# Flamingo-style cross-attention layer with quantized projections and ternary feed-forward weights

A Trainium2 kernel in raw Bass, and a series of changes to it. Each change is traced through the code, then its result is given.

The kernel runs 32 iterations (four batches of eight head groups), and each engine has its own program that walks the same numbered slots from `FIRST` to `PAST`; tables such as `RAMP_LOAD`, `X_AT` and `JOB_AT` say in which slot a step is queued. SP loads weight tiles into the three `raw` buffers, the vector, scalar and Pool engines center, scale and split them into high and low halves, and the tensor engine multiplies them with the quantized `xq` and the context, then forms scores and value products in PSUM banks. The next batch's rows are normalized, transposed and quantized in between, and background jobs prepare the output and ternary feed-forward weights in `raw[0]` and `raw[1]`. Named semaphores order the engines: `Queue.wait_ge` skips a wait already passed, and `job_tables` and `ring_tables` compute the counts and bank hand-overs when the kernel is built.

## The inputs

The reference program's inputs, by name, type and shape:

~~~text
x: float32 [4, 512, 512]
ctx_2048: float32 [4, 512, 512]
g_xattn: float32 [1]
g_ffn: float32 [1]
L0_xattn_ln_w: float32 [512]
L0_xattn_ln_b: float32 [512]
L0_xattn_wq: float32 [2048, 512]
L0_xattn_wq_scale: float32 []
L0_xattn_q_in_scale: float32 [512]
L0_xattn_wqx: float32 [2048, 512]
L0_xattn_wqx_scale: float32 []
L0_xattn_qx_in_scale: float32 [512]
L0_xattn_wk: float32 [1024, 512]
L0_xattn_wk_scale: float32 []
L0_xattn_k_in_scale: float32 [512]
L0_xattn_wv: float32 [1024, 512]
L0_xattn_wv_scale: float32 []
L0_xattn_v_in_scale: float32 [512]
L0_xattn_w_kv_x: float32 [2048, 512]
L0_xattn_qln_w: float32 [128]
L0_xattn_qln_b: float32 [128]
L0_xattn_kln_w: float32 [128]
L0_xattn_kln_b: float32 [128]
L0_xattn_qxln_w: float32 [128]
L0_xattn_qxln_b: float32 [128]
L0_xattn_kxln_w: float32 [128]
L0_xattn_kxln_b: float32 [128]
L0_xattn_wproj: float32 [512, 4096]
L0_xattn_proj_w_scale: float32 []
L0_xattn_proj_in_scale: float32 []
L0_xattn_proj_smooth: float32 [4096]
L0_ffn_w_gate_up: float32 [4096, 512]
L0_ffn_w_down: float32 [512, 2048]
~~~

## The kernel

This version passes the check below. Parts that the changes do not touch are left out, as marked.

~~~python
from contextlib import ExitStack
import concourse.bass as bass
from concourse import mybir
ALU = mybir.AluOpType
ACT = mybir.ActivationFunctionType
AX = mybir.AxisListType.X
F32 = mybir.dt.float32
F16 = mybir.dt.float16
BF16 = mybir.dt.bfloat16
U16 = mybir.dt.uint16
RMAX = bass.bass_isa.ReduceOp.max
EPS = 1e-5
MAGIC = 12582912.0
NB, S, DM, D, NG = 4, 512, 512, 128, 8
NT = NB * 4
NIT = NB * NG
SLOTS = 16
NSLOT = NIT * SLOTS
NHC = NIT * 4
VSCALE = 2.0 ** -14
PSCALE = 2.0 ** 11
HEAD_VEC = [0, 0, 1, 1, 2, 3]
HEAD_ORDER = [0, 4, 1, 5, 2, 3]
RATIO_OF = [0, 0, 1, 1, 2, 3]
FIRST, PAST = -26, NSLOT + 20
PVLAG = 9
PVS = ((0,), (1, 2), (3,), ())
GEMM_AT = 9
TILES = ((0, 0), (0, 1), (1, 0), (1, 1), (2, 0), (2, 1), (3, 0), (3, 1))
HEADS_AT = (10, 12, 14, 16, 18, 22)
FACTORS_AT = 6
TILE_LOAD = (-8, -4, -3, -1, -13, -12)
RAMP_LOAD = (-27, -26, -25, -20, -20, -19)
W0_AT = -22
PREP = {"mean": 2, "near": 3, "far": 4, "hi": 5, "lo": 6}
KV_AT = {"spread": 3, "whole": 4, "fac": 5}
KV_PREP = {"part": 2, "mid": 6, "hi": 7, "lo": 8}
STORE_W = 10
POOL_HI = 2
ACT_NORM = 2 * 4
WG_AT, CAT_AT, X2_AT = (444, 490), (474, 498), 507
RAMP = -4
OUT_AT = {"clip": 17, "field": 18, "step": 19, "add": 20, "sub": (21, 23), "store": 26}
JOBS_FROM, TERN_FROM = 92, 309
SCALE_AT = {"sum": 303, "whole": 308, "fac": 309}
FLAG_AT = {"sum": 306, "whole": 324, "fac": 325}
X_AT = {
    "load": (1, 2, 3, 4),
    "stats": (6, 8, 9, 10),
    "rstd": (10,),
    "norm": (13, 14, 15, 16),
    "turn": (19, 24, 35, 51),
    "ctx": (62, 63, 64, 65),
    "quant": tuple(range(62, 102)),
    "bound": (70, 72, 74, 76),
    "cxp": (82,),
    "cxs": (83,),
    "cxw": (84,),
    "cxf": (85,),
    "mid": (90, 92, 94, 96),
    "parts": (104, 104, 104, 104),
}
EARLY = (0, 8, 16, 24, 31)
SPLIT = (23, 29)
COLS = [(0, 256, 0), (256, 512, 1), (512, 640, 2), (640, 768, 3)]
def tiles_at(n, step=0):
    it, j = divmod(n - GEMM_AT + 2 * SLOTS, SLOTS)
    return [(it, *TILES[j // 2])] if j % 2 == step and 0 <= it < NIT else []
def heads_at(n):
    out = []
    for o in range(6):
        it, j = divmod(n - HEADS_AT[o] + SLOTS, SLOTS)
        if j == 0 and 0 <= it < NIT:
            out.append((it, o))
    return out
def place_of(it, t):
    return it * 6 + (t if it < 2 else (t + 2) % 6)
def load_slot(it, t):
    return RAMP_LOAD[t] if it == 1 else (it - 2) * SLOTS + TILE_LOAD[t]
def tiles_of(n, after):
    return [(it, t) for it in range(1, NG) for t in (4, 5, 0, 1, 2, 3) if load_slot(it, t) == n - after]
def prep_at(n, what):
    return [(it, t) for it, t in tiles_of(n, PREP[what]) if t < 4]
def kv_prep_at(n, what):
    return [(it, t) for it, t in tiles_of(n, KV_PREP[what]) if t >= 4]
def kv_at(n, what):
    return [it for it in range(1, NG) if n == load_slot(it, 4) + KV_AT[what]]
def x_steps(n, what):
    b, at = divmod(n, NG * SLOTS)
    if not 0 <= b < NB - 1:
        return []
    return [(b + 1, t) for t, when in enumerate(X_AT[what]) if when == at]
def out_at(n):
    hc, t = divmod(n - PVLAG, 4)
    return [hc] if 0 <= hc < NHC and t == 2 else []
def pairs_at(n, when):
    pair, j = divmod(n - when, 8)
    return [pair] if j == 0 and 0 <= pair < NHC // 2 else []
def stored(pairs, i):
    return 16 * ((pairs - i + 2) // 3)
SUMS = [("sum", "wgu", j, j) for j in range(32)] + [("sum", "wd", j, 32 + j) for j in range(16)]
SPLITS = [("split", "wp", j, j) for j in range(32)]
JOBS = [t for i in range(16) for t in SUMS[3 * i:3 * i + 3] + SPLITS[2 * i:2 * i + 2]]
JOBS += [("scale", None, 0, 0)]
JOBS += [("tern", "wgu", j, j) for j in range(32)] + [("tern", "wd", j, 32 + j) for j in range(16)]
K0 = 6 * NG
LAST_SPLIT = max(m for m, job in enumerate(JOBS) if job[0] == "split")
LAST_SUM = max(m for m, job in enumerate(JOBS) if job[0] == "sum")
def job_slots():
    scale = JOBS.index(("scale", None, 0, 0))
    at = {JOBS_FROM + m * 8 // 3: m for m in range(scale)}
    at.update({TERN_FROM + (m - scale) * 8 // 3: m for m in range(scale, len(JOBS))})
    at[JOBS_FROM - 4] = -1
    return at
JOB_AT = job_slots()
def job_tables():
    value, before = {}, {}
    count = {}
    store, summed = {}, {}
    def up(name, m):
        count[name] = count.get(name, 0) + (16 if name.startswith(("l_st", "raw")) else 1)
        value[name, m] = count[name]
    for k in range(K0):
        up(f"raw_ld{k % 3}", k)
    for m, (what, _, _, _) in enumerate(JOBS):
        i = (K0 + m) % 2
        before[m] = (store.get(i), summed.get(i))
        if what != "scale":
            up(f"raw_ld{i}", K0 + m)
        if what == "sum":
            up("l_sum", m)
        elif what == "tern":
            up("l_t1", m)
            up("l_t2", m)
            up(f"l_st{i}", m)
            store[i] = m
        elif what == "split":
            for name in ("l_hi", "l_lo", f"l_st{i}", "l_ab"):
                up(name, m)
            store[i] = summed[i] = m
    return value, before
JV, JB = job_tables()
def wait_b_n(q, tiles):
    q.wait_ge("b_n", min(tiles, ACT_NORM))
    q.wait_ge("b_na", tiles - ACT_NORM)
def ring_tables():
    order = []
    for n in range(FIRST, PAST):
        now = [("AB"[half], it * 4 + tt) for it, tt, half in tiles_at(n)]
        now += [("T", it * 6 + o) for it, o in heads_at(n)]
        now += [("X", 4 * b + kt) for b, kt in x_steps(n, "turn")]
        now += [("W", it) for it in kv_at(n, "whole")] + [("C", b) for b, _ in x_steps(n, "cxw")]
        now += [("S", 0)] * (n == SCALE_AT["whole"]) + [("F", 0)] * (n == FLAG_AT["whole"])
        order += [(n, use) for use in now]
    bank, older = {}, {}
    last = {k: ("X0", 0) for k in range(4)}
    long, short = [5, 6, 0, 1, 2, 3], [7]
    for n, use in order:
        if n >= RAMP:
            long = [k for k in long if k >= 5]
        turn = long if use[0] in "AB" else short
        k = turn.pop(0)
        turn.append(k)
        bank[use] = k
        if k in last:
            older[use] = last[k]
        last[k] = use
    return bank, older, [last[k] for k in range(4)]
BANK, OLDER, RAMP_LAST = ring_tables()
def xy_value(b, kt, v):
    return v * 4 + kt + 1 if b == 0 else 16 * b + 4 * kt + v + 1
def xq_value(b, v):
    return v + 1 if b == 0 else 4 + 8 * (b - 1) + 2 * v + 2
class Queue:
    def __init__(self, engine, name, sems):
        self.e, self.name, self.sems = engine, name, sems
        self.passed, self.links = {}, 0
    def wait_ge(self, sem, value):
        if value > self.passed.get(sem, 0):
            self.passed[sem] = value
            self.e.wait_ge(self.sems[sem], value)
    def done(self, instruction):
        self.links += 1
        instruction.then_inc(self.sems[self.name], 1)
        self.e.wait_ge(self.sems[self.name], self.links)
SEMS = (
    "const x_ld ctx_ld w_ld0 w_ld1 raw_ld0 raw_ld1 raw_ld2 w_st0 w_st1 cat_st0 cat_st1 cat_st2 l_st0 l_st1 "
    "wg_ld wd_ld wpl_ld cat_ld0 cat_ld1 x2_ld0 x2_ld1 o_st0 o_st1 "
    "pre_v pre_p pre_a pre_h pre_r pre_f pre_w const_ready x_mv x_rs x_n x_tr xy x_w x_q "
    "cx_pt cxp cxs cxw cxf cx_md cx_hi cx_lo wxp wxs wxw wxf wx_pt wm wc w_hi w_dn gf "
    "ga gb vh vx_lo a_st b_st a_rs b_rs a_n b_n b_na hd_tr y32 hd_hi hd_lo "
    "scores mx exp rc sc hi lo tr0 tr1 tr2 tr3 pv o_y o_c o_w o_q "
    "l_sum l_r l_ar l_sc l_t1 l_t2 l_hi l_lo l_ab l_fr l_fa flag "
    "id_b pj x1 f_mv f_rs h1b h1_tr h1t gu sl hh hx h2m hq m3 h2_tr hqt dn fin "
    "pe_own dve_own act_own pool_own sp_own"
).split()
def flamingo(nc, x, ctx, w4, wkv, lnp, insc, hln, smooth, scal, wp, wgu, wd, ident, out):
    ws = nc.dram_tensor("ws", (NG, 128, 8192), F16, kind="Internal").ap()
    catd = nc.dram_tensor("catd", (NB, 128, 32, S), F16, kind="Internal").ap()
    wpld = nc.dram_tensor("wpld", (128, 32, 512), F16, kind="Internal").ap()
    wgt = nc.dram_tensor("wgt", (128, 32, 512), BF16, kind="Internal").ap()
    wdt = nc.dram_tensor("wdt", (128, 16, 512), BF16, kind="Internal").ap()
    with ExitStack() as top:
        psum = top.enter_context(nc.psum_tensor("psum", [128, 8, 512], F32))
        def sbt(stack, name, shape, dt):
            return stack.enter_context(nc.sbuf_tensor(name, shape, dt))
# ... lines 207 to 276 left out
        SB = lambda n: psum[:, n % 4, :]
        OB = psum[:, 4, :]
        PJ = lambda T: psum[:, 2 if T == 1 else 0, :]
        TR = psum[:, 1, :].bitcast(BF16)
        DN = psum[:, 2, :]
        AB = [(psum[:, 3, :], psum[:, 4, :]), (psum[:, 5, :], psum[:, 6, :])]
        TR2 = psum[:, 7, :].bitcast(BF16)
        WBANK = lambda it: psum[:, BANK["W", it] if it else 4, 0:128]
        CBANK = lambda b: psum[:, BANK["C", b] if b else 4, 128:256]
        XBANK = lambda b, kt: psum[:, BANK["X", 4 * b + kt], :] if b > 0 else psum[:, kt, :]
        def out_place(hc):
            it, s = divmod(hc, 4)
            b, g = divmod(it, NG)
            return it, s, b, s // 2 * 16 + g * 2 + s % 2
        def pt_part(n):
            return pt[n // 4 % 2][:].rearrange("p u t s -> p (u t) s")[:, :, n % 4 * 128:(n % 4 + 1) * 128]
        s = {name: top.enter_context(nc.semaphore("s_" + name)) for name in SEMS}
# ... lines 294 to 302 left out
        def weights_over(q):
            q.wait_ge("gb", NIT * 4)
            q.wait_ge("cx_lo", NB * 4)
            q.wait_ge("l_ab", JV["l_ab", LAST_SPLIT])
            for m in (len(JOBS) - 2, len(JOBS) - 1):
                q.wait_ge(f"l_st{(K0 + m) % 2}", JV[f"l_st{(K0 + m) % 2}", m])
        def sp_program(handle):
            q = Queue(handle, "sp_own", s)
            e = q.e
            def load_x(b, t):
                q.wait_ge("cx_lo", 4 * b)
                e.dma_start(xt[:, t, :], x[b * S + t * 128:b * S + (t + 1) * 128, :]).then_inc(s["x_ld"], 16)
            def load_ctx(b, kt):
                q.wait_ge("x_tr", 4 * b + 4)
                e.dma_start(xt[:, kt, :], ctx[b][:, kt, :]).then_inc(s["ctx_ld"], 16)
            def load_raw(it, t):
                k = place_of(it, t)
                q.wait_ge("w_dn", k - 2)
                src = wkv[it][:, (t - 4) * 512:(t - 3) * 512] if t >= 4 else w4[it][:, t * 768:(t + 1) * 768]
                e.dma_start(raw[k % 3][:, 0:src.shape[1]], src).then_inc(s[f"raw_ld{k % 3}"], 16)
            def store_w(it, k):
                cols = slice(k * 1024, (k + 1) * 1024)
                q.wait_ge("w_dn", it * 6 + 6)
                e.dma_start(ws[it][:, cols], wbt[:, it % 2, cols]).then_inc(s[f"w_st{it % 2}"], 16)
            def load_w(it, k):
                cols = slice(k * 1024, (k + 1) * 1024)
                q.wait_ge("gb", (it - 1) * 4)
                q.wait_ge(f"w_st{it % 2}", 128 * (NG // 2))
                e.dma_start(wbt[:, it % 2, cols], ws[it % NG][:, cols]).then_inc(s[f"w_ld{it % 2}"], 16)
            def turn(n):
                q.wait_ge("hi", n + 1)
                q.wait_ge("lo", n + 1)
                q.wait_ge("pv", n // 4 - 1)
                e.dma_start_transpose(pt_part(n), pp[n % 4][:].rearrange("p u t -> p (u t)")).then_inc(s[f"tr{n % 4}"], 16)
            def load_job(m):
# ... lines 338 to 343 left out
                elif JOBS[m - 2][0] == "sum":
                    q.wait_ge("l_sum", JV["l_sum", m - 2])
                elif JOBS[m - 2][0] == "tern":
                    q.wait_ge("l_t2", JV["l_t2", m - 2])
                elif JOBS[m - 2][0] == "split":
                    q.wait_ge("l_ab", JV["l_ab", m - 2])
                e.dma_start(raw[k % 2][:, 0:512], late_src[src][:, j, :]).then_inc(s[f"raw_ld{k % 2}"], 16)
            def store_job(m):
                what, src, j, _ = JOBS[m]
                i = (K0 + m) % 2
                if what == "tern":
                    q.wait_ge("l_t2", JV["l_t2", m])
                    dst = wgt if src == "wgu" else wdt
                    e.dma_start(dst[:, j, :], raw[i][:, 512:768].bitcast(BF16)).then_inc(s[f"l_st{i}"], 16)
                elif what == "split":
                    q.wait_ge("l_lo", JV["l_lo", m])
                    e.dma_start(wpld[:, j], raw[i][:, 512:768].bitcast(F16)).then_inc(s[f"l_st{i}"], 16)
            def load_cat(u):
                b, h = divmod(u, 2)
                if u >= 2:
                    q.wait_ge("pj", 2 * (u - 2) + 2)
                for i in range(3):
                    q.wait_ge(f"cat_st{i}", stored((b + 1) * NG * 2, i))
                e.dma_start(cat[u % 2][:], catd[b][:, :, h * 256:(h + 1) * 256]).then_inc(s[f"cat_ld{u % 2}"], 16)
            def load_cat_part(u, k):
                q.wait_ge("gb", (NIT - 1 + u) * 4)
                for i in range(3):
                    q.wait_ge(f"cat_st{i}", stored(NG * 2, i))
                e.dma_start(cat[u][:, 4 * k:4 * k + 4, :], catd[0][:, 4 * k:4 * k + 4, u * 256:(u + 1) * 256]).then_inc(
                    s[f"cat_ld{u}"], 16)
            def load_x2(T):
                q.wait_ge("x1", T - 1)
                e.dma_start(xr2[T % 2], x[T * 128:(T + 1) * 128, :]).then_inc(s[f"x2_ld{T % 2}"], 16)
            def load_wg(c):
                q.wait_ge("gb", (NIT - NG * (c < 8)) * 4)
                for m in (len(JOBS) - 2, len(JOBS) - 1):
                    q.wait_ge(f"l_st{(K0 + m) % 2}", JV[f"l_st{(K0 + m) % 2}", m])
                e.dma_start(wgs[:, c // 4, c % 4 * 1024:(c % 4 + 1) * 1024].rearrange("p (c n) -> p c n", c=2),
                            wgt[:, 2 * c:2 * c + 2, :]).then_inc(s["wg_ld"], 16)
# ... lines 383 to 394 left out
            for n in range(FIRST, PAST):
# ... lines 396 to 423 left out
                for i in range(2):
# ... lines 425 to 428 left out
                    if n == X2_AT + i:
                        q.wait_ge("l_ab", JV["l_ab", LAST_SPLIT])
                        load_x2(i)
            weights_over(q)
# ... lines 433 to 446 left out
        def pe_program(handle):
            q = Queue(handle, "pe_own", s)
            e = q.e
            def read(kind, i):
# ... lines 451 to 457 left out
                elif kind == "X0":
                    q.wait_ge("xy", 16)
                elif kind == "X":
                    q.wait_ge("xy", 4 * i + 4)
                elif kind == "W":
                    q.wait_ge("wxf", i + 1)
# ... lines 464 to 467 left out
            def free_bank(use):
                if use in OLDER:
                    read(*OLDER[use])
            def w_whole(it):
                if it:
                    free_bank(("W", it))
                else:
                    q.wait_ge("cxf", 1)
                q.wait_ge("wxs", it + 1)
                e.matmul(WBANK(it), ones[:], spread[:], start=True, stop=True).then_inc(s["wxw"], 1)
            def c_whole(b):
                if b:
                    free_bank(("C", b))
                q.wait_ge("cxs", b + 1)
                e.matmul(CBANK(b), ones[:], spread[:], start=True, stop=True).then_inc(s["cxw"], 1)
            def scale_whole():
                free_bank(("S", 0))
                q.wait_ge("l_r", 1)
                e.matmul(psum[:, BANK["S", 0], 0:2], ones[:], wsc[:, 0:2], start=True, stop=True).then_inc(s["l_ar"], 1)
            def flag_whole():
                free_bank(("F", 0))
                q.wait_ge("l_fr", 1)
                e.matmul(psum[:, BANK["F", 0], 0:1], ones[:], lsum[:, 32:33], start=True,
                         stop=True).then_inc(s["l_fa"], 1)
            def x_turn(b, kt):
# ... lines 493 to 499 left out
                ins.then_inc(s["x_tr"], 1)
            def gemm(it, tt, part):
                b, i, n = it // NG, it % 2, it * 4 + tt
                xv = xq[b % 2][:].bitcast(F16)
# ... lines 504 to 512 left out
                if part < 3 and tt == 0:
                    q.wait_ge("x_q", xq_value(b, (0, 1, 3)[part]))
                if part == 3 and tt == 0:
                    q.wait_ge("cx_lo", 4 * b + 4)
# ... lines 517 to 546 left out
            def scores(n):
                it, sl_ = divmod(n, SLOTS)
                att, h, st = sl_ // 8, sl_ // 4 % 2, sl_ % 4
                i, jq, jk = it % 2, att * 2 + h, 4 + att
                q.wait_ge("hd_lo", it * 6 + max(HEAD_ORDER.index(jq), HEAD_ORDER.index(jk)) + 1)
                q.wait_ge("lo", n - 3)
                if n < 4:
# ... lines 554 to 571 left out
            def project(T, k0, k1):
                u = T // 2
                rows = cat[u % 2][:, :, T % 2 * 128:(T % 2 + 1) * 128]
                if k0 == 0:
# ... lines 576 to 578 left out
                    if T == 0:
                        q.wait_ge("l_hi", JV["l_hi", LAST_SPLIT])
                        q.wait_ge("flag", 1)
                        flag_value.append(e.value_load(flag[0:1, 0:1], min_val=0, max_val=1))
# ... lines 583 to 598 left out
            def gate_up(T, k):
# ... lines 600 to 607 left out
                ins.then_inc(s["gu"], 1)
            def turn_h2(T, half_):
                n = T * 2 + half_
                q.wait_ge("hq", n + 1)
# ... lines 612 to 685 left out
        def dve_program(handle):
            q = Queue(handle, "dve_own", s)
            e = q.e
            def factor(bank, whole, fac, kind, n):
                q.wait_ge(kind + "w", n + 1)
                q.done(e.tensor_reduce(whole, bank, AX, ALU.max))
                q.done(e.tensor_scalar(whole, whole, 1e-30, None, ALU.max))
                q.done(e.reciprocal(fac, whole))
                e.tensor_scalar(fac, fac, 1024.0, None, ALU.mult).then_inc(s[kind + "f"], 1)
            def ctx_part(b, kt):
                q.wait_ge("ctx_ld", 64 * (b + 1))
                q.wait_ge("cxp", b)
                e.tensor_reduce(cpt[:, kt:kt + 1], xt[:, kt, :], AX, ALU.max,
                                apply_absolute_value=True).then_inc(s["cx_pt"], 1)
            def ctx_max(b):
                q.wait_ge("cx_pt", 4 * b + 4)
                e.tensor_reduce(cmx[:, b, 0:1], cpt[:], AX, ALU.max, apply_absolute_value=True).then_inc(s["cxp"], 1)
            def ctx_factor(b):
                factor(CBANK(b), cmx[:, b, 1:2], cfa[:, b:b + 1], "cx", b)
            def ctx_lo(b, kt):
                q.wait_ge("cx_hi", 4 * b + kt + 1)
                e.tensor_tensor(ctxh[:, 1, kt, :], xt[:, kt, :], ctxh[:, 0, kt, :], ALU.subtract).then_inc(s["cx_lo"], 1)
            def head_sums(it, t):
                k = place_of(it, t)
                r, h = raw[k % 3], 2 if t >= 4 else 5
                src = r[:, 0:512].rearrange("p (k n) -> p k n", k=2)[:, :, 0:128] if t >= 4 else \
                    r[:, 0:640].rearrange("p (k n) -> p k n", k=5)
                q.wait_ge(f"raw_ld{k % 3}", JV[f"raw_ld{k % 3}", k])
                q.wait_ge("wc", k - 2)
                return e.tensor_reduce(wmean[:, k % 3, 0:h], src, AX, ALU.add)
            def head_means(it, t):
                k = place_of(it, t)
                q.done(head_sums(it, t))
                e.scalar_tensor_tensor(wmean[:, k % 3, :], wmean[:, k % 3, :], -1.0 / D, ratio[:, t, 0:5],
                                       ALU.mult, ALU.mult).then_inc(s["wm"], 1)
            def kv_part(it, t):
                head_sums(it, t).then_inc(s["wx_pt"], 1)
                last = e.tensor_reduce(wmx[:, it, t - 2:t - 1], raw[place_of(it, t) % 3][:, 0:512], AX, ALU.max,
                                       apply_absolute_value=True)
                if t == 5:
                    q.done(last)
                    e.tensor_tensor(wmx[:, it, 0:1], wmx[:, it, 2:3], wmx[:, it, 3:4], ALU.max).then_inc(s["wxp"], 1)
            def kv_factor(it):
                k = place_of(it, 4) % 3
                factor(WBANK(it), wmx[:, it, 1:2], wfa[:, it:it + 1], "wx", it)
                q.wait_ge("wxf", it + 1)
                q.wait_ge("wx_pt", 2 * it + 2)
                e.tensor_scalar(wmean[:, k:k + 2, 0:2], wmean[:, k:k + 2, 0:2], -1.0 / D, wfa[:, it:it + 1],
                                ALU.mult, ALU.mult).then_inc(s["wm"], 2)
            def x_stats(b, t):
                if t == 0:
                    q.wait_ge("x_ld", 64 * (b + 1))
                q.wait_ge("x_rs", b)
                q.done(e.bn_stats(xst[:, t, :], xt[:, t, :]))
                e.bn_aggr(xmv[:, t, :], xst[:, t, :]).then_inc(s["x_mv"], 1)
            def x_norm(b, t):
                q.wait_ge("x_rs", b + 1)
                e.tensor_scalar(xt[:, t, :], xt[:, t, :], xmv[:, t, 0:1], xr[:, t, 3:4],
                                ALU.subtract, ALU.mult).then_inc(s["x_n"], 1)
            def to_e4m3(src, tmp, dst):
                q.done(e.tensor_scalar(src, src, 448.0, -448.0, ALU.min, ALU.max))
                q.done(e.tensor_scalar(tmp.bitcast(U16), src.bitcast(U16), 0x7F80, None, ALU.bitwise_and))
                q.done(e.tensor_scalar(tmp, tmp, 24.0, 0.375, ALU.mult, ALU.max))
                q.done(e.tensor_tensor(src, src, tmp, ALU.add))
                return e.tensor_tensor(dst, src, tmp, ALU.subtract)
            def x_quant(b, k):
                part, step = divmod(k, 5)
                v, half_ = divmod(part, 2)
                src = xq[b % 2][:, v, half_ * 1024:(half_ + 1) * 1024]
                tmp, done = xtmp[:], s["x_w"]
                if step == 0:
                    q.wait_ge("xy", xy_value(b, 3, v))
                q.wait_ge("x_w", ((b - 1) * 8 + part) * 4 + step)
                if step == 0:
                    e.tensor_scalar(src, src, 448.0, -448.0, ALU.min, ALU.max).then_inc(done, 1)
                elif step == 1:
                    q.wait_ge("x_q", 4 + (b - 1) * 8 + part)
                    e.tensor_scalar(tmp.bitcast(U16), src.bitcast(U16), 0x7F80, None, ALU.bitwise_and).then_inc(done, 1)
                elif step == 2:
                    e.tensor_scalar(tmp, tmp, 24.0, 0.375, ALU.mult, ALU.max).then_inc(done, 1)
                elif step == 3:
                    e.tensor_tensor(src, src, tmp, ALU.add).then_inc(done, 1)
                else:
                    e.tensor_tensor(src.bitcast(F16), src, tmp, ALU.subtract).then_inc(s["x_q"], 1)
            def x_quant_first(v):
                q.wait_ge("xy", xy_value(0, 3, v))
                src = xq[0][:, v, :]
                tmp = pt[0][:, 0].rearrange("p t s -> p (t s)").bitcast(BF16)
                to_e4m3(src, tmp, src.bitcast(F16)).then_inc(s["x_q"], 1)
            def v_lo(it, tt):
                n, ix = it * 4 + tt, it % 3
                bank = psum[:, BANK["B", n], :]
                q.wait_ge("vh", n + 1)
                e.scalar_tensor_tensor(vv[ix][:, tt, 1], bank.rearrange("p (a b) -> p a b", a=2)[:, :, 128:256], VSCALE,
                                       vv[ix][:, tt, 0], ALU.mult, ALU.subtract).then_inc(s["vx_lo"], 1)
# ... lines 781 to 787 left out
            def stats_b(it, tt):
                n = it * 4 + tt
                q.wait_ge("gb", n + 1)
                q.wait_ge("b_rs", n - 1)
                bank = psum[:, BANK["B", n], :].rearrange("p (h i) -> p i h", h=2)
                e.bn_stats(bst[n % 2][:], bank[:, 0:128, :]).then_inc(s["b_st"], 1)
# ... lines 794 to 809 left out
            def row_max(n):
                q.wait_ge("scores", n + 1)
                q.wait_ge("exp", n - 7)
                e.tensor_reduce(nmx[:, n % 8:n % 8 + 1], SB(n), AX, ALU.max, negate=True).then_inc(s["mx"], 1)
            def recip(n):
                k = slice(n % 8, n % 8 + 1)
                q.wait_ge("exp", n + 1)
                e.reciprocal(psm[:, k], psm[:, k]).then_inc(s["rc"], 1)
            def lo(n):
                k = n % 4
                q.wait_ge("hi", n + 1)
                e.scalar_tensor_tensor(pp[k][:, 1, :], SB(n), prs[:, n % 8:n % 8 + 1], pp[k][:, 0, :],
                                       ALU.mult, ALU.subtract).then_inc(s["lo"], 1)
            def out_step(pair, step):
                y, tmp = cy[pair % 3][:], cc[:]
                q.wait_ge("o_c", pair + 1)
                q.wait_ge("o_w", 3 * pair + step)
                if step == 0:
                    q.wait_ge("o_q", 2 * pair)
                    ins = e.tensor_scalar(tmp.bitcast(U16), y.bitcast(U16), 0x7F80, None, ALU.bitwise_and)
                elif step == 1:
                    ins = e.tensor_scalar(tmp, tmp, 24.0, 0.375, ALU.mult, ALU.max)
                else:
                    ins = e.tensor_tensor(y, y, tmp, ALU.add)
                ins.then_inc(s["o_w"], 1)
            def job(m):
                if JOBS[m][0] != "tern":
                    return
                i = (K0 + m) % 2
                f, ob = raw[i][:, 0:512], raw[i][:, 512:768].bitcast(BF16)[:, 0:512]
                stored, summed = JB[m]
                q.wait_ge("l_t1", JV["l_t1", m])
                q.wait_ge(f"l_st{i}", JV[f"l_st{i}", stored])
                q.wait_ge("l_ab", JV["l_ab", summed])
                q.done(e.tensor_scalar(ob, f, MAGIC, 1.0, ALU.subtract, ALU.min))
                e.tensor_scalar(ob, ob, -1.0, None, ALU.max).then_inc(s["l_t2"], 1)
            def weight_sums():
                q.wait_ge("l_sum", JV["l_sum", LAST_SUM])
                q.done(e.tensor_reduce(wsc[:, 0:1], wsum[:, 0:32], AX, ALU.add))
                e.tensor_reduce(wsc[:, 1:2], wsum[:, 32:48], AX, ALU.add).then_inc(s["l_r"], 1)
            def weight_scales():
                q.wait_ge("l_ar", 1)
                for k, size in ((4, 4096 * 512), (5, 2048 * 512)):
                    q.done(e.tensor_scalar(wsc[:, k:k + 1], psum[:, BANK["S", 0], k - 4:k - 3], 1.0 / size, EPS, ALU.mult, ALU.max))
                e.reciprocal(wsc[:, 6:8], wsc[:, 4:6]).then_inc(s["l_sc"], 1)
            def low_sum():
                q.wait_ge("l_ab", JV["l_ab", LAST_SPLIT])
                e.tensor_reduce(lsum[:, 32:33], lsum[:, 0:32], AX, ALU.add).then_inc(s["l_fr"], 1)
            def low_flag():
                q.wait_ge("l_fa", 1)
                e.tensor_scalar(flag[:], psum[:, BANK["F", 0], 0:1], 0.0, None, ALU.not_equal).then_inc(s["flag"], 1)
            def residual(T):
                xx, m = x1[T % 3], am[T % 3]
                q.wait_ge("pj", T + 1)
                q.wait_ge(f"x2_ld{T % 2}", 16 * (T // 2 + 1))
# ... lines 865 to 871 left out
                q.done(e.tensor_reduce(m[:, 0:1], h1[:], AX, ALU.max, apply_absolute_value=True))
                q.done(e.tensor_scalar(m[:, 0:1], m[:, 0:1], EPS, None, ALU.max))
                q.done(e.reciprocal(m[:, 1:2], m[:, 0:1]))
                q.done(e.tensor_scalar(m[:, 1:2], m[:, 1:2], 127.0, None, ALU.mult))
# ... lines 876 to 892 left out
            def quant_h(T):
# ... lines 894 to 900 left out
                for half_ in range(2):
                    part = slice(half_ * 1024, (half_ + 1) * 1024)
                    e.tensor_scalar(hh[:, part], hh[:, part], m[:, 1:2], MAGIC, ALU.mult, ALU.add).then_inc(s["h2m"], 1)
                for half_ in range(2):
                    part = slice(half_ * 1024, (half_ + 1) * 1024)
                    q.wait_ge("h2m", 2 * T + half_ + 1)
                    q.wait_ge("h2_tr", (T - 1) * 2 + half_ + 1)
                    e.tensor_scalar(hq[:, part], hh[:, part], MAGIC, 127.0, ALU.subtract, ALU.min).then_inc(s["hq"], 1)
                e.tensor_scalar(m[:, 3:4], m[:, 2:3], tg[:, 1:2], None, ALU.mult).then_inc(s["m3"], 1)
            def finish(T):
                q.wait_ge("dn", T + 1)
                q.wait_ge("m3", T + 1)
                q.wait_ge(f"o_st{T % 2}", 16 * (T // 2))
                e.scalar_tensor_tensor(fo[T % 2][:], DN, am2[T % 3][:, 3:4], x1[T % 3][:],
                                       ALU.mult, ALU.add).then_inc(s["fin"], 1)
# ... lines 916 to 983 left out
            def stats(n):
                for it, tt, half in tiles_at(n):
                    if half == 0:
                        stats_a(it, tt)
                    else:
                        stats_b(it, tt)
# ... lines 990 to 1050 left out
        def act_program(handle):
            q = Queue(handle, "act_own", s)
            e = q.e
            def x_turned(b, kt, v):
# ... lines 1055 to 1058 left out
                e.activation(xq[b % 2][:, v, kt * 512:(kt + 1) * 512], XBANK(b, kt), ACT.Identity,
                             bias=ybi[:, v, kt:kt + 1], scale=ysc[:, v, kt:kt + 1]).then_inc(s["xy"], 1)
            def w_mid(it, kt, first, last):
                k = place_of(it, kt)
                q.wait_ge("wm", k + 1)
# ... lines 1064 to 1071 left out
            def w_hi(it, kt):
                k, i = place_of(it, kt), it % 2
                q.wait_ge("wc", k + 1)
                q.wait_ge("gb", (it - 1) * 4)
                q.wait_ge(f"w_st{i}", 128 * (it // 2))
                e.activation(wb[i][:, 0, kt, :], raw[k % 3][:], ACT.Copy).then_inc(s["w_hi"], 1)
            def kv_mid(it, t):
# ... lines 1079 to 1081 left out
                for kt in range(2):
                    e.activation(r[:, kt, 0:128], r[:, kt, 0:128], ACT.Identity, bias=wmean[:, k % 3, kt:kt + 1],
                                 scale=wfa[:, it:it + 1])
                e.activation(r[:, :, 128:256], r[:, :, 128:256], ACT.Copy, scale=wfa[:, it:it + 1]).then_inc(s["wc"], 1)
            def kv_hi(it, t):
                k, i = place_of(it, t), it % 2
# ... lines 1088 to 1092 left out
            def ctx_mid(b, kt):
                q.wait_ge("cxf", b + 1)
                e.activation(xt[:, kt, :], xt[:, kt, :], ACT.Copy, scale=cfa[:, b:b + 1]).then_inc(s["cx_md"], 1)
            def ctx_hi(b, kt):
                q.wait_ge("cx_md", 4 * b + kt + 1)
                q.wait_ge("gb", b * NG * 4)
                e.activation(ctxh[:, 0, kt, :], xt[:, kt, :], ACT.Copy).then_inc(s["cx_hi"], 1)
            def v_hi(it, tt):
# ... lines 1101 to 1104 left out
                e.activation(vv[ix][:, tt, 0], bank.rearrange("p (a b) -> p a b", a=2)[:, :, 128:256], ACT.Copy,
                             scale=VSCALE).then_inc(s["vh"], 1)
            def norm_b(it, tt):
                n = it * 4 + tt
# ... lines 1109 to 1113 left out
                e.activation(xh[it % 2][:, tt, 5, :], bank[:, 256:384], ACT.Copy,
                             scale=brs[n % 2][:, 1, 1:2]).then_inc(s["b_na"], 1)
            def head_y(it, o):
                n = it * 6 + o
                vec = HEAD_VEC[HEAD_ORDER[o]]
                q.wait_ge("hd_tr", n + 1)
                q.wait_ge("hd_lo", n - 1)
                e.activation(y32[n % 2][:], psum[:, BANK["T", n], :], ACT.Identity, bias=hb[:, vec:vec + 1],
                             scale=hw[:, vec:vec + 1]).then_inc(s["y32"], 1)
            def exps(n):
                k = slice(n % 8, n % 8 + 1)
                q.wait_ge("mx", n + 1)
                q.wait_ge("sc", n - 7)
                e.activation(SB(n), SB(n), ACT.Exp, bias=nmx[:, k], accum_out=psm[:, k]).then_inc(s["exp"], 1)
            def scale(n):
                k = slice(n % 8, n % 8 + 1)
                q.wait_ge("rc", n + 1)
                q.wait_ge("lo", n - 7)
                e.activation(prs[:, k], psm[:, k], ACT.Copy, scale=PSCALE).then_inc(s["sc"], 1)
            def hi(n):
                q.wait_ge("sc", n + 1)
                q.wait_ge(f"tr{n % 4}", 16 * (n // 4))
                e.activation(pp[n % 4][:, 0, :], SB(n), ACT.Copy, scale=prs[:, n % 8:n % 8 + 1]).then_inc(s["hi"], 1)
            def o_out(hc):
                it, k, _, ft = out_place(hc)
# ... lines 1139 to 1142 left out
                e.activation(cy[hc // 2 % 3][:, hc % 2 * 512:(hc % 2 + 1) * 512], OB, ACT.Copy,
                             scale=f).then_inc(s["o_y"], 1)
            def job_hi(m):
                j, i = JOBS[m][2], (K0 + m) % 2
                q.wait_ge(f"raw_ld{i}", JV[f"raw_ld{i}", K0 + m])
                e.activation(wps[:, j, :], raw[i][:, 0:512], ACT.Copy).then_inc(s["l_hi"], 1)
            def job(m):
# ... lines 1150 to 1152 left out
                if what == "sum":
                    q.wait_ge(f"raw_ld{i}", JV[f"raw_ld{i}", K0 + m])
                    e.activation(f, f, ACT.Abs, accum_out=wsum[:, col:col + 1]).then_inc(s["l_sum"], 1)
                elif what == "tern":
                    k = 6 if src == "wgu" else 7
                    q.wait_ge(f"raw_ld{i}", JV[f"raw_ld{i}", K0 + m])
                    q.wait_ge("l_sc", 1)
                    e.activation(f, f, ACT.Identity, bias=magic[:], scale=wsc[:, k:k + 1]).then_inc(s["l_t1"], 1)
                elif what == "split":
                    q.wait_ge("l_lo", JV["l_lo", m])
                    e.activation(f, o.bitcast(F16)[:, 0:512], ACT.Abs, accum_out=lsum[:, j:j + 1]).then_inc(s["l_ab"], 1)
            q.wait_ge("const", 96)
            e.activation(tg[:], scal_s[:, 6:8], ACT.Tanh).then_inc(s["pre_a"], 1)
# ... lines 1166 to 1234 left out
            def copy_h1(T):
                q.wait_ge("h1_tr", T + 1)
                q.wait_ge("gu", (T - 2) * 4 + 4)
                e.activation(h1t[T % 2][:].rearrange("p k t -> p (k t)"), TR[:, 0:512], ACT.Copy).then_inc(s["h1t"], 1)
            def silu(T, k):
                n = T * 4 + k
                q.wait_ge("gu", n + 1)
                q.wait_ge("hh", n - 1)
                e.activation(sl[n % 2][:], AB[n % 2][0], ACT.Silu, scale=am[T % 3][:, 2:3]).then_inc(s["sl"], 1)
            def copy_h2(T, half_):
                n = T * 2 + half_
                q.wait_ge("h2_tr", n + 1)
# ... lines 1247 to 1264 left out
        def pool_program(handle):
            q = Queue(handle, "pool_own", s)
            e = q.e
            def w_spread(it):
                q.wait_ge("wxp", it + 1)
                q.wait_ge("wxw", it)
                q.wait_ge("cxw", 1)
                e.tensor_scalar(spread[:], idf[:], wmx[:, it, 0:1], 1.0, ALU.mult, ALU.mult).then_inc(s["wxs"], 1)
            def c_spread(b):
                q.wait_ge("cxp", b + 1)
                q.wait_ge("cxw", b)
                if b:
                    q.wait_ge("wxw", NG)
                e.tensor_scalar(spread[:], idf[:], cmx[:, b, 0:1], 1.0, ALU.mult, ALU.mult).then_inc(s["cxs"], 1)
# ... lines 1279 to 1289 left out
            def ctx_lo(b, kt):
                q.wait_ge("cx_hi", 4 * b + kt + 1)
                e.tensor_tensor(ctxh[:, 1, kt, :], xt[:, kt, :], ctxh[:, 0, kt, :], ALU.subtract).then_inc(s["cx_lo"], 1)
            def w_hi(it, kt):
                k, i = place_of(it, kt), it % 2
                q.wait_ge("wc", k + 1)
                q.wait_ge("gb", (it - 1) * 4)
                q.wait_ge(f"w_st{i}", 128 * (it // 2))
                e.tensor_scalar(wb[i][:, 0, kt, :], raw[k % 3][:], 1.0, 1.0, ALU.mult, ALU.mult).then_inc(s["w_hi"], 1)
# ... lines 1299 to 1305 left out
            def w_lo(it, kt):
                k, i = place_of(it, kt), it % 2
                q.wait_ge("w_hi", k + 1)
                e.tensor_tensor(wb[i][:, 1, kt, :], raw[k % 3][:], wb[i][:, 0, kt, :], ALU.subtract).then_inc(s["w_dn"], 1)
            def kv_lo(it, t):
                k, i, h = place_of(it, t), it % 2, slice(2 * t - 8, 2 * t - 6)
                q.wait_ge("w_hi", k + 1)
                e.tensor_tensor(wkvb[i][:, 1, h], raw[k % 3][:, 0:512].rearrange("p (k n) -> p k n", k=2),
                                wkvb[i][:, 0, h], ALU.subtract).then_inc(s["w_dn"], 1)
# ... lines 1315 to 1346 left out
            def head_hi(it, o):
                j, n = HEAD_ORDER[o], it * 6 + o
                q.wait_ge("y32", n + 1)
                q.wait_ge("scores", (it - 1) * SLOTS)
                e.tensor_scalar(qk[it % 2][:, j, 0, :], y32[n % 2][:], 1.0, 1.0, ALU.mult,
                                ALU.mult).then_inc(s["hd_hi"], 1)
            def head_lo(it, o):
                j, n = HEAD_ORDER[o], it * 6 + o
                q.wait_ge("hd_hi", n + 1)
                e.tensor_tensor(qk[it % 2][:, j, 1, :], y32[n % 2][:], qk[it % 2][:, j, 0, :],
                                ALU.subtract).then_inc(s["hd_lo"], 1)
            def out_clip(pair):
                y = cy[pair % 3][:]
                q.wait_ge("o_y", 2 * pair + 2)
                e.tensor_scalar(y, y, 448.0, -448.0, ALU.min, ALU.max).then_inc(s["o_c"], 1)
            def out_sub(hc):
                half_ = slice(hc % 2 * 512, (hc % 2 + 1) * 512)
                y, tmp = cy[hc // 2 % 3][:, half_], cc[:, half_]
                q.wait_ge("o_w", hc // 2 * 3 + 3)
                e.tensor_tensor(y.bitcast(F16), y, tmp, ALU.subtract).then_inc(s["o_q"], 1)
            def job(m):
                what, _, j, _ = JOBS[m]
                i = (K0 + m) % 2
                f, o = raw[i][:, 0:512], raw[i][:, 512:768]
                if what == "split":
                    stored, summed = JB[m]
                    q.wait_ge("l_hi", JV["l_hi", m])
                    if stored is not None:
                        q.wait_ge(f"l_st{i}", JV[f"l_st{i}", stored])
                        q.wait_ge("l_ab", JV["l_ab", summed])
                    e.tensor_tensor(o.bitcast(F16)[:, 0:512], f, wps[:, j, :], ALU.subtract).then_inc(s["l_lo"], 1)
            q.wait_ge("pre_v", 1)
            q.done(e.partition_all_reduce(rcm[:], cm[:], 128, RMAX))
            e.partition_all_reduce(hm[:], ha[:], 128, RMAX).then_inc(s["pre_p"], 1)
            x_rstd(0)
            q.wait_ge("pre_r", 1)
            e.tensor_tensor(hf[:], hr2[:], root[:], ALU.pow).then_inc(s["pre_f"], 1)
            q.wait_ge("x_n", 4)
            for t in range(3):
                w_lo(0, t)
            c_spread(0)
            w_lo(0, 3)
            w_spread(0)
            for kt in range(4):
                ctx_lo(0, kt)
            group_factors(0)
            kv_lo(0, 4)
            kv_lo(0, 5)
            for n in range(FIRST, PAST):
                ph, j = divmod(n, SLOTS)
                for it, tt, half in tiles_at(n - 1):
                    if half == 0:
# ... lines 1399 to 1443 left out
def layout(i):
    import numpy as np
    get = lambda k: np.asarray(i[k])
    L = lambda k: get("L0_xattn_" + k)
# ... lines 1448 to 1474 left out
def kernel(**inputs):
# ... lines 1476 to 1479 left out
    args = [nc.dram_tensor(k, v.shape, mybir.dt.from_np(v.dtype), kind="ExternalInput").ap()
            for k, v in arrays.items()]
    out = nc.dram_tensor("out_0", (NB * S, DM), F32, kind="ExternalOutput").ap()
# ... lines 1483 to 1486 left out
~~~

## The check

Each version is built for the chip and then run in the instruction-level simulator with its race detector on. The run must end, and the outputs must be finite and agree with the reference within bounds. A version can fail by a data race (a PSUM bank conflict among them), a semaphore race, a deadlock, NaN or inf, wrong values, a read of memory that it has not written, or a refusal by the build. The simulator fills memory that was never written with NaN and refuses most reads of bytes that still belong to an earlier tile.

## Change 1, to the kernel above

~~~diff
--- before.py
+++ after.py
@@ -754,7 +754,7 @@
                 src = xq[b % 2][:, v, half_ * 1024:(half_ + 1) * 1024]
                 tmp, done = xtmp[:], s["x_w"]
                 if step == 0:
-                    q.wait_ge("xy", xy_value(b, 3, v))
+                    q.wait_ge("xy", xy_value(b, 2 * half_ + 1, v))
                 q.wait_ge("x_w", ((b - 1) * 8 + part) * 4 + step)
                 if step == 0:
                     e.tensor_scalar(src, src, 448.0, -448.0, ALU.min, ALU.max).then_inc(done, 1)
@@ -839,8 +839,10 @@
                 f, ob = raw[i][:, 0:512], raw[i][:, 512:768].bitcast(BF16)[:, 0:512]
                 stored, summed = JB[m]
                 q.wait_ge("l_t1", JV["l_t1", m])
-                q.wait_ge(f"l_st{i}", JV[f"l_st{i}", stored])
-                q.wait_ge("l_ab", JV["l_ab", summed])
+                if stored is not None:
+                    q.wait_ge(f"l_st{i}", JV[f"l_st{i}", stored])
+                if summed is not None:
+                    q.wait_ge("l_ab", JV["l_ab", summed])
                 q.done(e.tensor_scalar(ob, f, MAGIC, 1.0, ALU.subtract, ALU.min))
                 e.tensor_scalar(ob, ob, -1.0, None, ALU.max).then_inc(s["l_t2"], 1)
             def weight_sums():
~~~

The change makes each `x_quant` part wait for the `xy` count of its own half's last tile, and puts the `l_st` and `l_ab` waits of the vector engine's `job` under None tests. Two things are to be checked: whether `xy_value(b, 2 * half_ + 1, v)` covers every `x_turned` write to `src`, and whether every ternary job still gets the waits that protect `ob`.

`x_turned` writes `xq[b % 2][:, v, kt * 512:(kt + 1) * 512]` and adds one to `xy`; half 0 of `src` is `kt` 0 and 1, half 1 is `kt` 2 and 3. For batch 1 `xy_value` is 16 + 4·kt + v + 1, so part 0 waits for 21 and part 1 for 29. The Trainium skill's PSUM page calls the ScalarE queue strict FIFO, so 21 means that `kt` 0 and 1 are written for `v` 0; `kt` 2 and 3 touch other columns. Part 2 asks for 22, below the 29 already passed, and `xy` only grows. Parts 3, 5 and 7 ask for 30, 31 and 32. Every write to `src` is covered.

Ternary jobs are `m` 81 to 128, and the splits end at 78 and 79. A split sets both `store[i]` and `summed[i]`, so `JB[81]` is (79, 79) and `JB[82]` is (78, 78); a ternary job replaces only `store[i]`, so `JB[83]` is (81, 79). No field is None. Job 81 still waits for `l_st1` 256 and `l_ab` 32 before writing `ob`, and each later one keeps both waits.

Verdict: it passes the check.

Result: the version passed the check.

## Change 2, to the kernel above

~~~diff
--- before.py
+++ after.py
@@ -51,7 +51,7 @@
     "norm": (13, 14, 15, 16),
     "turn": (19, 24, 35, 51),
     "ctx": (62, 63, 64, 65),
-    "quant": tuple(range(62, 102)),
+    "quant": tuple(28 + k * 19 // 10 for k in range(40)),
     "bound": (70, 72, 74, 76),
     "cxp": (82,),
     "cxs": (83,),
~~~

The change starts the forty `x_quant` steps of each batch at slot 28 instead of 62 and spreads them out to slot 102. Two things are to be checked: whether each step-0 wait on `xy` can be met by `x_turn` and `x_turned` calls that need nothing queued behind that step, and whether `x_q` reaches `xq_value` before the next batch's `gemm` needs it.

`xy_value(1, 3, 0)` is 16 + 12 + 0 + 1 = 29, the count after `x_turned(1, 3, 0)`, and `x_turn(1, 3)` has slot 51 in `"turn"`. `x_quant(1, 0)` now stands in vector slot 28 with that wait. The tensor engine comes to slot 51 only past the score chunks before it, and `scores(31)` waits for `lo` 28. That count is `lo(27)` on the vector queue, behind the waiting step; the Trainium skill's PSUM page calls VectorE's queue strict FIFO. So the vector engine waits for `x_turned(1, 3, 0)`, which waits for `x_turn(1, 3)`, which stands behind `scores(31)`, which waits for the vector engine. The scalar engine is held too: `scale(28)` waits for `rc` 29 from `recip(28)`, also behind the step. The circle is closed.

The last step, `k` 39, falls in slot 28 + 74 = 102, and the first `gemm` of iteration 8 in slot 105. Two parts per `v` give `x_q` 6, 8 and 12 for `v` 0, 1 and 3, as `xq_value` asks. These counts fit, but `x_q` stays at 4, because the first step never passes.

Verdict: it deadlocks.

Result: the version deadlocked.

~~~text
DeadlockException: Deadlock detected!
simulate(): machine quiescent with 22 timeline(s) still parked — deadlock:
  core 0 I-17337: parked on SemWait { wait: SyncWait { sync_type: semaphore, id: 136, ant_name: Some("s_xy"), wait_mode: sem_ge_imm, wait_value: Some(29), wait_reg: None }, receive_overhead_ns: 7 }
  core 0 I-17339: parked on DeviceAcquire { device: Engine { engine: DVE, component: WAIT_STAGE }, role: OTHER, parts: DeviceParts { mask: 65535, mode: 0 } }
  core 0 I-17341: parked on DeviceAcquire { device: Engine { engine: DVE, component: WAIT_STAGE }, role: OTHER, parts: DeviceParts { mask: 65535, mode: 0 } }
  core 0 I-17343: parked on DeviceAcquire { device: Engine { engine: DVE, component: WAIT_STAGE }, role: OTHER, parts: DeviceParts { mask: 65535, mode: 0 } }
[cut]
~~~

## Change 3, to the kernel above

~~~diff
--- before.py
+++ after.py
@@ -30,7 +30,8 @@
 HEADS_AT = (10, 12, 14, 16, 18, 22)
 FACTORS_AT = 6
 TILE_LOAD = (-8, -4, -3, -1, -13, -12)
-RAMP_LOAD = (-27, -26, -25, -20, -20, -19)
+RAMP_LOAD = (-27, -26, -25, -16, -14, -13)
+NEXT_LOAD = (-4, 0, 1, 2, -8, -7)
 W0_AT = -22
 PREP = {"mean": 2, "near": 3, "far": 4, "hi": 5, "lo": 6}
 KV_AT = {"spread": 3, "whole": 4, "fac": 5}
@@ -76,7 +77,7 @@
 def place_of(it, t):
     return it * 6 + (t if it < 2 else (t + 2) % 6)
 def load_slot(it, t):
-    return RAMP_LOAD[t] if it == 1 else (it - 2) * SLOTS + TILE_LOAD[t]
+    return (RAMP_LOAD, NEXT_LOAD)[it - 1][t] if it <= 2 else (it - 2) * SLOTS + TILE_LOAD[t]
 def tiles_of(n, after):
     return [(it, t) for it in range(1, NG) for t in (4, 5, 0, 1, 2, 3) if load_slot(it, t) == n - after]
 def prep_at(n, what):
~~~

The change delays three weight-tile loads of iteration 1 and gives iteration 2 its own load table, `NEXT_LOAD`, while later iterations keep `TILE_LOAD`. Two things are to be checked: whether `kv_lo(1, 5)` finishes without waiting on a `gemm` that needs it, and whether `w_spread(3)`, through `wxp`, `kv_part(3, 5)` and its load's `w_dn` wait, needs only `w_lo` calls queued ahead of it.

`kv_lo(1, 5)`, place 11, waits for `w_hi` 12. Behind that count, `kv_part(1, 4)`, `kv_part(1, 5)` and `kv_factor(1)` are in slots −12, −11 and −9, and the two loads wait for `w_dn` 8 and 9, from `w_lo(1, 1)` and `w_lo(1, 2)` in slots −20 and −19. These stand before slot −7, the first `gemm` slot of iteration 1; `kv_hi(1, 5)` and `kv_lo(1, 5)` follow in slots −6 and −5, behind parts 0 and 1 of its first tile, which need only `w_dn` 10, from `w_lo(1, 3)` in slot −10, and before part 3 in slot −4, the first that needs `w_dn` 12.

`w_spread(3)` in Pool slot 6 waits for `wxp` 4 from `kv_part(3, 5)`, place 19, whose load waits for `w_dn` 17. Places 12 to 14 finish in Pool slots 0, 1 and 2, which makes 15; `w_lo(2, 1)` is in slot 6 and `w_lo(2, 2)`, the 17th, in slot 7, behind `w_spread(3)`. That is a circle.

Another is met first. `kv_part(3, 4)`, place 18, in vector slot 5 waits for `raw_ld0` 112; its load waits for `w_dn` 16, from `w_lo(2, 1)`. Pool opens slot 6 with `tiles_at(5)`, tile 3 of iteration 1, and needs the statistics from `stats_a(1, 3)`, queued on the vector engine behind `kv_part(3, 4)`. Vector, SP and Pool wait in a ring.

Verdict: it deadlocks.

Result: the version deadlocked.

~~~text
DeadlockException: Deadlock detected!
simulate(): machine quiescent with 8 timeline(s) still parked — deadlock:
  Core 0: PL waits for DVE, DVE waits for SP, SP waits for PL.
  The program has branches, so an instruction said to be still to come may never run.
  Core 0: PL is stuck at I-30730 (EventSemaphore, just before kernel.py:1335): s_a_st (Sem161) is 7 and must be >= 8. DVE I-17053 (BNStats, kernel.py:788) would add 1, but comes 7 instructions after I-17042, where DVE is stuck; 120 more instructions would add to it.
  Core 0: DVE is stuck at I-17042 (EventSemaphore, just before kernel.py:716): s_raw_ld0 (Sem105) is 96 and must be >= 112. SP I-123 (DMACopy, kernel.py:323) would add 16, but SP is stuck at it; 73 more instructions would add to it.
[cut]
~~~
